# A gated matrix-memory block followed by a six-layer windowed-attention transformer

A Trainium2 kernel in raw Bass, and a series of changes to it. Each change is traced through the code, then its result is given.

The first block walks eight units of 512 columns: PE forms gate rows, scores and `mixed_values` in PSUM, DVE normalises the mix and adds it to `xtok`, and ACT supplies Square, Ln, Exp and copies. In each unit the steps on `ST[3]`, `hmix`, `psq` and `ST[5]` form one chain counted by `second_step`, with 24 increments per unit, while `first_step` counts six increments for the next unit's weights and scores. The normalised result is transposed by PE into `QKV[0]` and copied by ACT into `xT`; `QKV[0]` and `QKV[1]` also serve as score banks through `SCX`. A six-layer transformer with windowed attention and a gated feed-forward part then runs over `xT`. Order between engines, and between a write and a later read of it on one engine, comes from explicit semaphore waits.

## The inputs

The reference program's inputs, by name, type and shape:

~~~text
x: float32 [64, 64, 128]
ctx_1024: float32 [64, 64, 128]
L0_xattn_igate_kernel: float32 [384, 4]
L0_xattn_igate_bias: float32 [4]
L0_xattn_fgate_kernel: float32 [384, 4]
L0_xattn_fgate_bias: float32 [4]
L0_xattn_outnorm_scale: float32 [128]
L0_ffn_Wqkv: float32 [6, 128, 3072]
L0_ffn_q_scale: float32 [6, 64]
L0_ffn_k_scale: float32 [6, 64]
L0_ffn_Wo: float32 [6, 1024, 128]
L0_ffn_ln_g: float32 [6, 128]
L0_ffn_ln_b: float32 [6, 128]
L0_ffn_W1: float32 [6, 128, 682]
L0_ffn_b1: float32 [6, 682]
L0_ffn_W2: float32 [6, 341, 128]
L0_ffn_b2: float32 [6, 128]
~~~

## The kernel

This version passes the check below. Parts that the changes do not touch are left out, as marked.

~~~python
from contextlib import ExitStack
import numpy as np
import concourse.bass as bass
from concourse import mybir
F32 = mybir.dt.float32
F32R = mybir.dt.float32r
BF16 = mybir.dt.bfloat16
I32 = mybir.dt.int32
ALU = mybir.AluOpType
ACT = mybir.ActivationFunctionType
AX_X = mybir.AxisListType.X
NSEQ, S, D = 64, 64, 128
NPAIR = NSEQ // 2
TOK = 2 * S
NTOK = NSEQ * S
NTILE = NPAIR
NQUAD = NTILE // 2
DEPTH, HEADS, DH = 6, 16, 64
INNER = HEADS * DH
XH = 4
XD = D // XH
FF = 341
FCH = [128, 128, FF - 256]
WINDOW = 32
NVEC = 9
MASKED = -1.0e30
MAGIC = float(0x5F3759DF)
WCOL = [0, INNER, 512, INNER + 512, 2 * INNER, 2 * INNER + 512]
UNITS = 8
LSTEPS, GSTEPS, ASTEPS, BSTEPS, BNORM = 8, 4, 6, 24, 16
SSTEPS = 14
def constants():
    half = np.arange(0, DH, 2, dtype=np.float64)
    inv_freq = 1.0 / 10000.0 ** (half / DH)
    t = np.arange(S, dtype=np.float64)
    freqs = np.concatenate([t[:, None] * inv_freq[None]] * 2, -1)
    base = (half + 0.4 * DH) / (1.4 * DH)
    scale = np.concatenate([base[None] ** ((t - S // 2) / (WINDOW // 2))[:, None]] * 2, -1)
    sign = np.where(np.arange(DH) < DH // 2, -1.0, 1.0)[None]
    rot = np.stack([8 * np.cos(freqs) * scale, 8 * sign * np.sin(freqs) * scale,
                    np.cos(freqs) / scale, sign * np.sin(freqs) / scale], 1)
    rot = np.tile(rot, (2, 1, 1)).astype(np.float32).reshape(TOK, 4 * DH)
    i, j = np.arange(S)[:, None], np.arange(S)[None]
    band = np.where((j <= i) & (j >= i - WINDOW), 0.0, MASKED).astype(np.float32)
    band = np.tile(band, (2, 8))
    causal = np.tile(np.where(i <= j, 0.0, MASKED).astype(np.float32), (2, 1))
    return rot, band, causal
def transformer_program(nc, x, ctx_in, wgate, bgate, outnorm, wqkv, qscale, kscale, wo, w1, w2, vec,
                        rot_c, band_c, causal_c, out):
    with ExitStack() as stack:
        def sb(name, shape, dt=F32):
            return stack.enter_context(nc.sbuf_tensor(name, shape, dt))
        def bank(name):
            return stack.enter_context(nc.psum_tensor(name, [128, 512], F32))
        def sem(name):
            return stack.enter_context(nc.semaphore(name))
        QKV = [bank("qkv0"), bank("qkv1")]
        TP = [bank("tp0"), bank("tp1")]
        SC = [bank("sc0"), bank("sc1")]
        OT = [bank("ot0"), bank("ot1")]
        SCX = [SC[0], SC[1], QKV[0], QKV[1]]
# ... lines 62 to 128 left out
        gexp = sb("gexp", [128, 1024])
        hmix = sb("hmix", [128, 512])
        psq = sb("psq", [128, 512])
        psm = sb("psm", [128, 12, 16])
        ld_x, ld_ctx, ld_small = sem("ld_x"), sem("ld_ctx"), sem("ld_small")
        ld_wqkv, ld_wo, ld_ffn = sem("ld_wqkv"), sem("ld_wo"), sem("ld_ffn")
        stored = sem("stored")
        const_made, const_init = sem("const_made"), sem("const_init")
        small_ready = sem("small_ready")
        norm_step, gate_step, scan_step, first_step, second_step = map(
            sem, ("norm_step", "gate_step", "scan_step", "first_step", "second_step"))
        ctx_staged, kept, scored, staged, mixed = map(sem, ("ctx_staged", "kept", "scored", "staged", "mixed"))
        x1_mm, x1_kept = sem("x1_mm"), sem("x1_kept")
        qkv_mm, t_mm, s_mm, pt_mm, pv_mm, wo_mm = map(sem, ("qkv_mm", "t_mm", "s_mm", "pt_mm", "pv_mm", "wo_mm"))
        centre_mm, var_mm, w1_mm, w2_mm = map(sem, ("centre_mm", "var_mm", "w1_mm", "w2_mm"))
        qk_sq, qkv_evac, qkt_evac, e_exp, pt_evac, ot_evac = map(
            sem, ("qk_sq", "qkv_evac", "qkt_evac", "e_exp", "pt_evac", "ot_evac"))
        fsq_done, fln_done, frs_done, gelu_done, whi_done = map(
            sem, ("fsq_done", "fln_done", "frs_done", "gelu_done", "whi_done"))
        ss_red, newton, qn_ready, u_ready, s_max, s_sub, e_sum, e_inv = map(
            sem, ("ss_red", "newton", "qn_ready", "u_ready", "s_max", "s_sub", "e_sum", "e_inv"))
        resid, xs_half, xs_ready, fx_ready, fn_step, fxn_ready, h_ready, ffn_done = map(
            sem, ("resid", "xs_half", "xs_ready", "fx_ready", "fn_step", "fxn_ready", "h_ready", "ffn_done"))
        wlo_done, tabs_ready, vec_ready = sem("wlo_done"), sem("tabs_ready"), sem("vec_ready")
        t_done, rot_ready, pn_ready = sem("t_done"), sem("rot_ready"), sem("pn_ready")
        end_mm, end_add = sem("end_mm"), sem("end_add")
        ST = [psm[:, k, :] for k in range(12)]
        HALVES = (slice(0, 64), slice(64, 128))
        def bc(ap, n):
            return ap.unsqueeze(2).broadcast_to([ap.shape[0], ap.shape[1], n])
        def mid(ap, n):
            return ap.unsqueeze(1).broadcast_to([ap.shape[0], n, ap.shape[1]])
        def g3(ap, n):
            return ap.rearrange("p (a n) -> p a n", n=n)
        def views(k, width):
            cols = bass.ds(k * width, width) if not isinstance(k, int) else slice(k * width, k * width + width)
            return xT[0:64, cols], g3(xT[64:128, cols], S)[:, :, 0:S - 1]
        def late(t):
            return g3(t[64:128, :], S)[:, :, 1:S]
# ... lines 168 to 207 left out
        def _(pool):
# ... lines 209 to 217 left out
            def rotate(n, i, first=False):
                tab = tabs[:, (i % 2) * 2 * DH:(i % 2) * 2 * DH + DH]
                pool.wait_ge(qn_ready, 4 * n + i + 1)
                if not first:
                    pool.wait_ge(t_mm, 4 * n + i - 3)
                gps.tensor_tensor(g3(tr[:, i, :], DH), g3(qn[:, i, :], DH), mid(tab, 8), ALU.mult).then_inc(t_done, 1)
                pool.wait_ge(t_done, 4 * n + i + 1)
                pool.wait_ge(u_ready, 4 * n + i + 1)
                gps.tensor_tensor(tr[:, i, :], tr[:, i, :], ur[:, i, :], ALU.add).then_inc(rot_ready, 1)
            def normalise(m, g):
                pool.wait_ge(e_inv, 2 * m + g + 1)
                gps.tensor_tensor(g3(es[:, g, :], S), g3(es[:, g, :], S), bc(sinv[:, g, :], S),
                                  ALU.mult).then_inc(pn_ready, 1)
            def step(n, a=True, b=True, first=False):
                if b:
                    normalise(n - 1, 0)
                if a:
                    rotate(n, 0, first)
                    rotate(n, 1, first)
                if b:
                    normalise(n - 1, 1)
                if a:
                    rotate(n, 2, first)
                    rotate(n, 3, first)
# ... lines 242 to 248 left out
        def _(pe):
            mm = nc.tensor.matmul
            def carry_wait(col=0):
                mm(OT[0][:, col:col + 1], identb[:], identb[:, 0:1], start=True, stop=True)
            def stage_transposes(u, first=False):
                pe.wait_ge(norm_step, LSTEPS * u + LSTEPS)
                pe.wait_ge(ctx_staged, u + 1)
                if not first:
                    pe.wait_ge(kept, u)
                for bk, src in zip(TP, (st_x, st_c)):
                    for k in range(4):
                        last = nc.tensor.transpose(bk[:, k * 128:(k + 1) * 128], src[:, k * 128:(k + 1) * 128], ident[:])
                last.then_inc(gate_step, 1)
            def gate_products(u):
                pe.wait_ge(gate_step, GSTEPS * u + 2)
                for k in range(4):
                    mm(SC[0][:, 8 * k:8 * k + 8], st_xT[:, k * 128:(k + 1) * 128], wg[:, 0, :], start=True, stop=False)
                    last = mm(SC[0][:, 8 * k:8 * k + 8], st_cT[:, k * 128:(k + 1) * 128], wg_kv[:], start=False, stop=True)
                last.then_inc(gate_step, 1)
# ... lines 268 to 278 left out
            nc.tensor.transpose(TP[1][:, 0:128], gro[:, 3, :], ident[:])
            nc.tensor.transpose(TP[1][:, 128:256], gro[:, 6, :], ident[:]).then_inc(scan_step, 1)
            def gate_rows_and_scores(u, first=False):
                pe.wait_ge(first_step, ASTEPS * u + 1)
                for k in range(4):
                    for h in range(XH):
                        for b in range(2):
                            c = k * XH + h
                            o = (k % 2) * 256 + h * 64
                            last = mm(TP[k // 2][HALVES[b], o:o + 64], st_sel[:, c:c + 1].broadcast_to([128, 64]),
                                      gro[:, 5, 64 * b:64 * b + 64], start=True, stop=True)
                last.then_inc(first_step, 1)
                if not first:
                    pe.wait_ge(x1_kept, u - 1)
                for k in range(4):
                    for b in range(2):
                        for h in range(XH):
                            c = k * 128 + 64 * b
                            last = mm(SCX[h][HALVES[b], k * 64:k * 64 + 64], st_cT[32 * h:32 * h + 32, c:c + 64],
                                      st_xT[32 * h:32 * h + 32, c:c + 64], start=True, stop=True,
                                      tile_position=(32 * h, 64 * b))
                last.then_inc(scored, 1)
            def mixed_values(u):
                pe.wait_ge(first_step, ASTEPS * u + ASTEPS)
                pe.wait_ge(staged, u + 1)
                carry_wait()
                for k in range(4):
                    for h in range(XH):
                        for b in range(2):
                            c = k * XH + h
                            o = (k % 2) * 132 + h * 33
                            last = mm(OT[k // 2][HALVES[b], o:o + 33], gexp[HALVES[b], c * 64:(c + 1) * 64],
                                      st_v[HALVES[b], c, :], start=True, stop=True)
                last.then_inc(second_step, 1)
            def mixed_transposes(u, last_unit=False):
                pe.wait_ge(second_step, BSTEPS * u + BSTEPS + (0 if last_unit else 1))
                if last_unit:
                    pe.wait_ge(x1_kept, u)
                for k in range(4):
                    last = nc.tensor.transpose(QKV[0][:, k * 128:(k + 1) * 128], st_x[:, k * 128:(k + 1) * 128], ident[:])
                last.then_inc(x1_mm, 1)
            gate_rows_and_scores(0, first=True)
            mixed_values(0)
            gate_rows_and_scores(1, first=True)
            with pe.Fori(1, UNITS - 1) as u:
                mixed_values(u)
                mixed_transposes(u - 1)
                gate_rows_and_scores(u + 1)
            mixed_values(UNITS - 1)
            mixed_transposes(UNITS - 2)
            mixed_transposes(UNITS - 1, last_unit=True)
            def project(n, par, i, first=False, layer=None):
                if layer is not None:
                    pe.wait_ge(whi_done, 6 * layer + i + 1)
                    pe.wait_ge(wlo_done, 6 * layer + i + 1)
                if not first or i >= 2:
                    pe.wait_ge(qkv_evac, 6 * n + i - 1)
                bk = QKV[i % 2]
                xh, xl = (t[:, par * 128:(par + 1) * 128] for t in (xs_hi, xs_lo))
                wh, wl = (t[:, WCOL[i]:WCOL[i] + 512] for t in (w_hi, w_lo))
                mm(bk[:], xh, wh, start=True, stop=False)
                mm(bk[:], xh, wl, start=False, stop=False)
                mm(bk[:], xl, wh, start=False, stop=True).then_inc(qkv_mm, 1)
            def transposes(m, i, first):
                if not first and i in (0, 3):
                    pe.wait_ge(pt_evac, 2 * m - 1 + i // 3)
                if i >= 2:
                    pe.wait_ge(qkt_evac, 4 * m + i - 1)
                pe.wait_ge(rot_ready, 4 * m + i + 1)
                for k in range(4):
                    last = nc.tensor.transpose(TP[i % 2][:, k * 128:(k + 1) * 128], tr[:, i, k * 128:(k + 1) * 128], ident[:])
                last.then_inc(t_mm, 1)
# ... lines 351 to 367 left out
            def prob_transposes(m, g, b=True):
                if g == 1 and b:
                    pe.wait_ge(qkt_evac, 4 * m + 6)
                pe.wait_ge(pn_ready, 2 * m + g + 1)
                for k in range(4):
                    last = nc.tensor.transpose(TP[g][:, k * 128:(k + 1) * 128], es[:, g, k * 128:(k + 1) * 128], ident[:])
                last.then_inc(pt_mm, 1)
# ... lines 375 to 392 left out
            def out_product(w, L):
                pe.wait_ge(ld_wo, 16 * L + 16)
                pe.wait_ge(ot_evac, w + 1)
                for k in range(8):
                    last = mm(OT[0][:, 0:128], wo_s[:, k, :], oT[:, k, :], start=(k == 0), stop=(k == 7))
                last.then_inc(wo_mm, 1)
            def ffn_centre(f, scored):
                pe.wait_ge(s_sub, scored)
                pe.wait_ge(fx_ready, f + 1)
                mm(SC[1][:, 0:256], centring[:], fx[:], start=True, stop=True).then_inc(centre_mm, 1)
            def ffn_var(f):
                pe.wait_ge(fsq_done, f + 1)
                mm(SC[1][:, 256:512], ones[:], fsq[:], start=True, stop=True).then_inc(var_mm, 1)
            def ffn_up(f, L, t):
                pe.wait_ge(resid, t + 1)
                pe.wait_ge(ld_ffn, 32 * L + 32)
                pe.wait_ge(fxn_ready, f + 1)
                for bk, parts in ((OT[0], ((1, 0), (1, 1))), (OT[1], ((1, 2), (0, 2))), (TP[1], ((0, 0), (0, 1)))):
                    for k, (gate, c) in enumerate(parts):
                        o = gate * FF + c * 128
                        last = mm(bk[0:FCH[c], k * 256:(k + 1) * 256], w1_s[:, o:o + FCH[c]], fxn[:], start=True, stop=True)
                    last.then_inc(w1_mm, 1)
            def ffn_down(f, scored):
                pe.wait_ge(s_sub, scored)
                pe.wait_ge(h_ready, 3 * f + 3)
                for c in range(3):
                    last = mm(SC[0][:, 0:256], w2_s[0:FCH[c], c, :], fh[0:FCH[c], c, :], start=(c == 0), stop=(c == 2))
                last.then_inc(w2_mm, 1)
# ... lines 421 to 500 left out
        def _(act):
            fn = nc.scalar.activation
            EPS = cst[:, 0:1]
            ONE = cst[:, 1:2]
            act.wait_ge(const_made, 6)
            act.wait_ge(ld_ctx, 32)
            def exp_ln_tables():
                nc.scalar.preload_act_table_set("natural_log_exp_and_others")
            exp_ln_tables()
            def ln_square(step, base):
                act.wait_ge(step, base + 3)
                fn(psq[:], st_x[:], ACT.Square).then_inc(step, 1)
            def ln_rstd(step, base):
                act.wait_ge(step, base + 5)
                fn(ST[2][:, 0:4], ST[2][:, 0:4], ACT.Ln, bias=EPS, scale=1.0 / D).then_inc(step, 1)
                act.wait_ge(step, base + 6)
                fn(ST[2][:, 0:4], ST[2][:, 0:4], ACT.Exp, scale=-0.5).then_inc(step, 1)
            def to_products(u):
                act.wait_ge(gate_step, GSTEPS * u + 1)
                nc.scalar.copy(st_xT[:], TP[0][:])
                nc.scalar.copy(st_cT[:], TP[1][:]).then_inc(gate_step, 1)
            def keep(u):
                nc.scalar.copy(xlT[:, bass.ds(u * 512, 512)], TP[0][:])
                nc.scalar.copy(xT[:, bass.ds(u * 512, 512)], TP[1][:]).then_inc(kept, 1)
# ... lines 525 to 535 left out
            act.wait_ge(scan_step, 3)
            fn(gpk[:, 2, :], gpk[:, 2, :], ACT.Exp).then_inc(scan_step, 1)
            act.wait_ge(scan_step, 4)
            fn(gpk[:, 2, :], gpk[:, 2, :], ACT.Ln, bias=ONE).then_inc(scan_step, 1)
            act.wait_ge(scan_step, 13)
            nc.scalar.copy(a_tok[:], TP[1][:, 0:128])
            fn(em_tok[:], TP[1][:, 128:256], ACT.Exp).then_inc(scan_step, 1)
            def first_operands(u):
                act.wait_ge(first_step, ASTEPS * u)
                nc.scalar.copy(ST[7][:, 0:1], ident[:, 0:1])
                nc.scalar.copy(st_xT[:], xlT[:, bass.ds(u * 512, 512)])
                nc.scalar.copy(st_cT[:], xT[:, bass.ds(u * 512, 512)])
                nc.scalar.copy(st_a[:], a_tok[:, bass.ds(u * 16, 16)])
                nc.scalar.copy(st_sel[:], ident[:, bass.ds(u * 16, 16)]).then_inc(first_step, 1)
            def second_operands(u):
                nc.scalar.copy(st_v[:, :, 0:XD], g3(ctok[:, bass.ds(u * 512, 512)], XD))
                nc.scalar.copy(st_em[:], em_tok[:, bass.ds(u * 16, 16)]).then_inc(staged, 1)
            def weights_exp(u):
                act.wait_ge(first_step, ASTEPS * u + 4)
                fn(gexp[:], gexp[:], ACT.Exp).then_inc(first_step, 1)
            def second_part(u, meanwhile=None):
                base = BSTEPS * u
                act.wait_ge(second_step, base + 9)
                fn(psq[:], hmix[:], ACT.Square).then_inc(second_step, 1)
                if meanwhile is not None:
                    weights_exp(meanwhile)
                act.wait_ge(second_step, base + 11)
                fn(ST[5][:], ST[5][:], ACT.Ln, bias=EPS, scale=1.0 / XD).then_inc(second_step, 1)
                act.wait_ge(second_step, base + 12)
                fn(ST[5][:], ST[5][:], ACT.Exp, scale=-0.5).then_inc(second_step, 1)
                ln_square(second_step, base + BNORM)
                ln_rstd(second_step, base + BNORM)
            def keep_x1(u):
                act.wait_ge(x1_mm, u + 1)
                nc.scalar.copy(ST[9][:, 0:1], ident[:, 0:1])
                nc.scalar.copy(xT[:, bass.ds(u * 512, 512)], QKV[0][:]).then_inc(x1_kept, 1)
            act.wait_ge(scan_step, SSTEPS)
            nc.scalar.copy(st_xT[:], xlT[:, 0:512])
            nc.scalar.copy(st_cT[:], xT[:, 0:512])
            nc.scalar.copy(st_a[:], a_tok[:, 0:16])
            nc.scalar.copy(st_sel[:], ident[:, 0:16]).then_inc(first_step, 1)
            second_operands(0)
            weights_exp(0)
            first_operands(1)
            second_part(0, meanwhile=1)
            second_operands(1)
            with act.Fori(1, UNITS - 1) as u:
                first_operands(u + 1)
                keep_x1(u - 1)
                second_part(u, meanwhile=u + 1)
                second_operands(u + 1)
            keep_x1(UNITS - 2)
            second_part(UNITS - 1)
            keep_x1(UNITS - 1)
            def split_hi(L, i, first=False):
                if i == 0:
                    act.wait_ge(ld_wqkv, 16 * L + 16)
                if not first:
                    act.wait_ge(qkv_mm, 6 * NTILE * L - 5 + i)
                sl = slice(WCOL[i], WCOL[i] + 512)
                nc.scalar.copy(w_hi[:, sl], w_raw[:, sl]).then_inc(whi_done, 1)
            def stationary_hi(n, par, local, early=False):
                if not early:
                    act.wait_ge(qkv_mm, 6 * n - 6)
                    act.wait_ge(xs_ready, n - 1)
                lo, hi = views(local, 128)
                half = slice(par * 128, par * 128 + 128)
                nc.scalar.copy(xs_hi[0:64, half], lo)
                nc.scalar.copy(late(xs_hi[:, half]), hi).then_inc(xs_half, 1)
            def ffn_input(f, q):
                act.wait_ge(resid, 2 * f + 2)
                lo, hi = views(q, 256)
                nc.scalar.copy(fx[0:64, :], lo)
                nc.scalar.copy(late(fx), hi).then_inc(fx_ready, 1)
            def square_qk(n, i, first):
                act.wait_ge(qkv_mm, 6 * n + i + 1)
                if not first or i >= 2:
                    act.wait_ge(ss_red, 4 * n + i - 1)
                fn(sq[:, i % 2, :], QKV[i % 2][:], ACT.Square).then_inc(qk_sq, 1)
            def evacuate_qk(n, i, first):
                if not first:
                    act.wait_ge(qn_ready, 4 * n + i - 3)
                nc.scalar.copy(raw[:, i, :], QKV[i % 2][:]).then_inc(qkv_evac, 1)
            def evacuate_v(n, i, par, early):
                act.wait_ge(qkv_mm, 6 * n + i + 1)
                if not early and i == 4:
                    act.wait_ge(pv_mm, 2 * n - 2)
                nc.scalar.copy(vt[:, par, (i - 4) * 512:(i - 3) * 512], QKV[i % 2][:]).then_inc(qkv_evac, 1)
            def evacuate_t(m, i, first):
                act.wait_ge(t_mm, 4 * m + i + 1)
                if not first:
                    act.wait_ge(s_mm, 2 * m - 1 + i // 2)
                dst = (qT, kT)[i % 2]
                nc.scalar.copy(dst[:, i // 2, :, :].rearrange("p k n -> p (k n)"), TP[i % 2][:]).then_inc(qkt_evac, 1)
            def exponent(m, g):
                act.wait_ge(s_sub, 2 * m + g + 1)
                fn(es[:, g, :], es[:, g, :], ACT.Exp).then_inc(e_exp, 1)
            def evacuate_pt(m, g, first):
                act.wait_ge(pt_mm, 2 * m + g + 1)
                if not first:
                    act.wait_ge(pv_mm, 2 * m - 1 + g)
                nc.scalar.copy(pT[:, g, :, :].rearrange("p k n -> p (k n)"), TP[g][:]).then_inc(pt_evac, 1)
            def evacuate_ot(m, first):
                act.wait_ge(pv_mm, 2 * m + 2)
                if not first:
                    act.wait_ge(wo_mm, m)
                for s in range(2):
                    last = nc.scalar.copy(oT[:, :, s * 64:s * 64 + 64], g3(OT[s][:], 64))
                last.then_inc(ot_evac, 1)
            def ffn_square(f):
                act.wait_ge(centre_mm, f + 1)
                fn(fsq[:], SC[1][:, 0:256], ACT.Square).then_inc(fsq_done, 1)
            def ffn_rstd(f):
                act.wait_ge(var_mm, f + 1)
                fn(fln[:], SC[1][:, 256:512], ACT.Ln, bias=EPS).then_inc(fln_done, 1)
                act.wait_ge(fln_done, f + 1)
                fn(frs[:], fln[:], ACT.Exp, scale=-0.5).then_inc(frs_done, 1)
            def ffn_gelu(f, L):
                act.wait_ge(vec_ready, L + 1)
                for c in range(3):
                    if c != 1:
                        act.wait_ge(w1_mm, 3 * f + 1 + c // 2)
                    src = OT[0][:, c * 256:(c + 1) * 256] if c < 2 else OT[1][0:FCH[2], 0:256]
                    fn(fh[0:FCH[c], c, :], src, ACT.Gelu, bias=vecs[0:FCH[c], 6 + c:7 + c]).then_inc(gelu_done, 1)
            def step(n, par, L, a=True, b=True, c=True, up=None, first=False, b_first=False, c_first=False,
                     early=False, split=None, nxt=None, up_q=None):
                m, t = n - 1, n - 2
                def hi(*chunks):
                    if split is not None:
                        for i in chunks:
                            split_hi(split, i, first)
# ... lines 667 to 716 left out
            act.wait_ge(small_ready, 1)
            act.wait_ge(x1_kept, UNITS)
            stationary_hi(0, 0, 0, early=True)
            step(0, 0, 0, b=False, c=False, first=True, early=True, split=0, nxt=1)
# ... lines 721 to 744 left out
        def _(dve):
            v = nc.vector
            tt, ts, stt = v.tensor_tensor, v.tensor_scalar, v.scalar_tensor_tensor
            v.memset(xs_hi[:].bitcast(F32), 0.0)
            v.memset(xs_lo[:].bitcast(F32), 0.0)
            v.memset(fx[:], 0.0)
            v.memset(gro[:, 7, :], 0.0).then_inc(const_made, 1)
            dve.wait_ge(ld_small, 16 * 13)
            dve.wait_ge(const_made, 6)
            v.tensor_copy(band[:], band_f[:])
            v.tensor_copy(identb[:], ident[:])
            tt(centring[:], ident[:], ones[:], ALU.subtract)
            v.tensor_copy(vecs[:], vecs_all[:, 0:NVEC]).then_inc(vec_ready, 1)
            tt(tabs[:], rot_base[:], scales[:, 0, :, :].rearrange("p a b -> p (a b)"), ALU.mult).then_inc(tabs_ready, 1)
            tt(wg_kv[:], wg[:, 1, :], wg[:, 2, :], ALU.add).then_inc(small_ready, 1)
            def ln_sums(step, base, xs, free=None):
                if base is not None:
                    dve.wait_ge(step, base)
                    v.memset(ST[8][:, 0:1], 0.0)
                else:
                    base = 0
                v.tensor_reduce(ST[0][:, 0:4], g3(xs, D), AX_X, ALU.add).then_inc(step, 1)
                dve.wait_ge(step, base + 1)
                ts(ST[1][:, 0:4], ST[0][:, 0:4], 1.0 / D, None, ALU.mult).then_inc(step, 1)
                dve.wait_ge(step, base + 2)
                if free is not None:
                    dve.wait_ge(*free)
                    v.memset(ST[8][:, 0:1], 0.0)
                tt(g3(st_x[:], D), g3(xs, D), bc(ST[1][:, 0:4], D), ALU.subtract).then_inc(step, 1)
                dve.wait_ge(step, base + 4)
                v.tensor_reduce(ST[2][:, 0:4], g3(psq[:], D), AX_X, ALU.add).then_inc(step, 1)
            def ln_scale(step, base):
                dve.wait_ge(step, base + 7)
                tt(g3(st_x[:], D), g3(st_x[:], D), bc(ST[2][:, 0:4], D), ALU.mult).then_inc(step, 1)
            def keep_gates(u):
                dve.wait_ge(gate_step, GSTEPS * u + 3)
                ts(gtok[:, bass.ds(u * 4, 4), :], g3(SC[0][:, 0:32], 8), 1.0, None, ALU.mult).then_inc(gate_step, 1)
            dve.wait_ge(ld_x, 32)
            ln_sums(norm_step, None, xtok[:, 0:512])
            ln_scale(norm_step, 0)
            with dve.Fori(0, UNITS - 1) as u:
                ln_sums(norm_step, LSTEPS * u + LSTEPS, xtok[:, bass.ds(u * 512 + 512, 512)], free=(gate_step, GSTEPS * u + 1))
                ln_scale(norm_step, LSTEPS * u + LSTEPS)
                keep_gates(u)
            keep_gates(UNITS - 1)
            dve.wait_ge(gate_step, UNITS * GSTEPS)
            tt(g3(gpk[:, 0, :], XH), gtok[:, :, 0:4], mid(bg[:, 0:4], NPAIR), ALU.add)
            tt(g3(gpk[:, 1, :], XH), gtok[:, :, 4:8], mid(bg[:, 4:8], NPAIR), ALU.add).then_inc(scan_step, 1)
            dve.wait_ge(scan_step, 1)
            ts(gpk[:, 2, :], gpk[:, 1, :], -1.0, None, ALU.mult).then_inc(scan_step, 1)
            dve.wait_ge(scan_step, 2)
            tt(gpk[:, 2, :], gpk[:, 2, :], gpk[:, 1, :], ALU.min).then_inc(scan_step, 1)
            dve.wait_ge(scan_step, 5)
            stt(gpk[:, 3, :], gpk[:, 1, :], 0.0, gpk[:, 2, :], ALU.min, ALU.subtract).then_inc(scan_step, 1)
# ... lines 799 to 804 left out
            dve.wait_ge(scan_step, 9)
            tt(gro[:, 3, :], gro[:, 1, :], gro[:, 2, :], ALU.subtract).then_inc(scan_step, 1)
            dve.wait_ge(scan_step, 10)
            for sl in HALVES:
# ... lines 809 to 811 left out
            ts(gro[:, 5, :], gro[:, 4, :], -1.0, None, ALU.mult)
            stt(gro[:, 6, :], gro[:, 2, :], -1.0, gro[:, 4, :], ALU.mult, ALU.subtract).then_inc(scan_step, 1)
            def log_weights(u):
                base = ASTEPS * u
                dve.wait_ge(first_step, base + 2)
                for k in range(2):
                    last = tt(g3(gexp[:, k * 512:(k + 1) * 512], S), g3(TP[k][:], S), bc(st_a[:, k * 8:(k + 1) * 8], S), ALU.add)
                last.then_inc(first_step, 1)
                dve.wait_ge(first_step, base + 3)
                stt(g3(gexp[:], S), g3(gexp[:], S), 0.0, mid(causal[:], 16), ALU.min, ALU.add).then_inc(first_step, 1)
            def weighted_scores(u):
                dve.wait_ge(first_step, ASTEPS * u + 5)
                dve.wait_ge(scored, u + 1)
                for h in range(XH):
                    e = gexp[:].rearrange("p (k h s) -> p k h s", k=4, h=XH)[:, :, h, :]
                    last = stt(e, g3(SCX[h][:, 0:256], S), float(XD) ** -0.5, e, ALU.mult, ALU.mult)
                last.then_inc(first_step, 1)
            def second_part(u, following=None, first=False):
                base = BSTEPS * u
                dve.wait_ge(second_step, base + 1)
                for k in range(2):
                    last = ts(ST[3][:, k * 8:(k + 1) * 8], g3(OT[k][:, 0:264], 33)[:, :, 32], -1.0, None, ALU.mult)
                last.then_inc(second_step, 1)
                dve.wait_ge(second_step, base + 2)
                for k in range(2):
                    last = tt(ST[3][:, k * 8:(k + 1) * 8], g3(OT[k][:, 0:264], 33)[:, :, 32], ST[3][:, k * 8:(k + 1) * 8], ALU.max)
                last.then_inc(second_step, 1)
                dve.wait_ge(second_step, base + 3)
                tt(ST[3], ST[3], st_em[:], ALU.max).then_inc(second_step, 1)
                dve.wait_ge(second_step, base + 4)
                ts(ST[3], ST[3], 1e-6, None, ALU.add).then_inc(second_step, 1)
                dve.wait_ge(second_step, base + 5)
                v.reciprocal(ST[3], ST[3]).then_inc(second_step, 1)
                dve.wait_ge(second_step, base + 6)
                for k in range(2):
                    last = tt(g3(hmix[:, k * 256:(k + 1) * 256], XD), g3(OT[k][:, 0:264], 33)[:, :, 0:32],
                              bc(ST[3][:, k * 8:(k + 1) * 8], XD), ALU.mult)
                last.then_inc(second_step, 1)
                dve.wait_ge(second_step, base + 7)
                v.tensor_reduce(ST[4], g3(hmix[:], XD), AX_X, ALU.add).then_inc(second_step, 1)
                dve.wait_ge(second_step, base + 8)
                ts(ST[4], ST[4], 1.0 / XD, None, ALU.mult).then_inc(mixed, 1)
                dve.wait_ge(mixed, u + 1)
                tt(g3(hmix[:], XD), g3(hmix[:], XD), bc(ST[4], XD), ALU.subtract).then_inc(second_step, 1)
                if following is not None:
                    log_weights(following)
                dve.wait_ge(second_step, base + 10)
                v.tensor_reduce(ST[5], g3(psq[:], XD), AX_X, ALU.add).then_inc(second_step, 1)
                dve.wait_ge(second_step, base + 13)
                tt(g3(hmix[:], XD), g3(hmix[:], XD), bc(ST[5], XD), ALU.mult).then_inc(second_step, 1)
                dve.wait_ge(second_step, base + 14)
                tt(g3(hmix[:], D), g3(hmix[:], D), mid(onorm[:], 4), ALU.mult).then_inc(second_step, 1)
                x1 = xtok[:, bass.ds(u * 512, 512)]
                dve.wait_ge(second_step, base + 15)
                tt(x1, x1, hmix[:], ALU.add).then_inc(second_step, 1)
                if following is not None:
                    weighted_scores(following)
                ln_sums(second_step, base + BNORM, x1, free=None if first else (x1_mm, u))
                ln_scale(second_step, base + BNORM)
            log_weights(0)
            weighted_scores(0)
            second_part(0, following=1, first=True)
            with dve.Fori(1, UNITS - 1) as u:
                second_part(u, following=u + 1)
            second_part(UNITS - 1)
            def split_lo(L, *chunks):
                for i in chunks:
                    dve.wait_ge(whi_done, 6 * L + i + 1)
                    sl = slice(WCOL[i], WCOL[i] + 512)
                    tt(w_lo[:, sl], w_raw[:, sl], w_hi[:, sl].bitcast(F32), ALU.subtract).then_inc(wlo_done, 1)
            def stationary_lo(n, par, local):
                dve.wait_ge(xs_half, n + 1)
                lo, hi = views(local, 128)
                half = slice(par * 128, par * 128 + 128)
                tt(xs_lo[0:64, half], lo, xs_hi[0:64, half].bitcast(F32), ALU.subtract)
                tt(late(xs_lo[:, half]), hi, late(xs_hi[:, half].bitcast(F32)), ALU.subtract).then_inc(xs_ready, 1)
            def sum_squares(n, i, first):
                dve.wait_ge(qk_sq, 4 * n + i + 1)
                if i == 0 and not first:
                    dve.wait_ge(newton, 12 * n)
                v.tensor_reduce(ss[:, 8 * i:8 * i + 8], g3(sq[:, i % 2, :], DH), AX_X, ALU.add).then_inc(ss_red, 1)
            def norm_op(n, k, first):
                y, a, b = nwt[:, 0, :], nwt[:, 1, :], nwt[:, 2, :]
# ... lines 895 to 910 left out
            def unit_qk(n, i, first):
                if i == 0:
                    dve.wait_ge(newton, 12 * n + 12)
                    dve.wait_ge(qkv_evac, 6 * n + 4)
                if i == 0 and not first:
                    dve.wait_ge(t_done, 4 * n)
                tt(g3(qn[:, i, :], DH), g3(raw[:, i, :], DH), bc(rinv[:, 8 * i:8 * i + 8], DH), ALU.mult).then_inc(qn_ready, 1)
            def sine_qk(n, i, first):
                dve.wait_ge(qn_ready, 4 * n + i + 1)
                if i == 0 and not first:
                    dve.wait_ge(rot_ready, 4 * n)
                o = (2 * (i % 2) + 1) * DH
                swapped = qn[:, i, :].rearrange("p (h t d) -> p h t d", t=2, d=32)[:, :, ::-1, :]
                tab = tabs[:, o:o + DH].rearrange("p (t d) -> p t d", t=2).unsqueeze(1).broadcast_to([128, 8, 2, 32])
                tt(ur[:, i, :].rearrange("p (h t d) -> p h t d", t=2, d=32), swapped, tab, ALU.mult).then_inc(u_ready, 1)
            def row_max(m, g):
                dve.wait_ge(s_mm, 2 * m + g + 1)
                v.tensor_reduce(smax[:, g, :], g3(SC[g][:], S), AX_X, ALU.max).then_inc(s_max, 1)
            def row_shift(m, g, first):
                dve.wait_ge(s_max, 2 * m + g + 1)
                if not first:
                    dve.wait_ge(pt_mm, 2 * m + g - 1)
                tt(g3(es[:, g, :], S), g3(SC[g][:], S), bc(smax[:, g, :], S), ALU.subtract).then_inc(s_sub, 1)
            def row_sum(m, g):
                dve.wait_ge(e_exp, 2 * m + g + 1)
                v.tensor_reduce(ssum[:, g, :], g3(es[:, g, :], S), AX_X, ALU.add).then_inc(e_sum, 1)
            def row_inverse(m, g, first):
                dve.wait_ge(e_sum, 2 * m + g + 1)
                if not first:
                    dve.wait_ge(pn_ready, 2 * m + g - 1)
                v.reciprocal(sinv[:, g, :], ssum[:, g, :]).then_inc(e_inv, 1)
            def residual(w, local):
                dve.wait_ge(wo_mm, w + 1)
                cols = bass.ds(local * 128, 128) if not isinstance(local, int) else slice(local * 128, local * 128 + 128)
                tt(xT[:, cols], OT[0][:, 0:128], xT[:, cols], ALU.add).then_inc(resid, 1)
            def ffn_scale(f):
                dve.wait_ge(frs_done, f + 1)
                tt(fxn[:], SC[1][:, 0:256], frs[:], ALU.mult).then_inc(fn_step, 1)
            def ffn_gain(f):
                dve.wait_ge(fn_step, f + 1)
                ts(fxn[:], fxn[:], vecs[:, 0:1], vecs[:, 1:2], ALU.mult, ALU.add).then_inc(fxn_ready, 1)
            def ffn_hidden(f):
                for c in (0, 1, 2):
                    dve.wait_ge(gelu_done, 3 * f + c + 1)
                    if c == 0:
                        dve.wait_ge(w1_mm, 3 * f + 3)
                    rows = slice(0, FCH[c])
                    src = TP[1][rows, c * 256:(c + 1) * 256] if c < 2 else OT[1][rows, 256:512]
                    stt(fh[rows, c, :], src, vecs[rows, 3 + c:4 + c], fh[rows, c, :], ALU.add, ALU.mult).then_inc(h_ready, 1)
            def ffn_residual(f, q):
                dve.wait_ge(w2_mm, f + 1)
                cols = bass.ds(q * 256, 256) if not isinstance(q, int) else slice(q * 256, q * 256 + 256)
                stt(xT[:, cols], SC[0][:, 0:256], vecs[:, 2:3], xT[:, cols], ALU.add, ALU.add).then_inc(ffn_done, 1)
            def new_tables(L, n):
                dve.wait_ge(t_done, 4 * n)
                tt(tabs[:], rot_base[:], scales[:, bass.ds(L, 1), :, :].rearrange("p o a b -> p (o a b)"),
                   ALU.mult).then_inc(tabs_ready, 1)
                dve.wait_ge(tabs_ready, L + 1)
            def step(n, par, a=True, b=True, w=None, up=None, down=None, down_q=None, nxt=None, first=False, b_first=False,
                     tables=None):
                m = n - 1
                def norm_ops(*ops):
                    if a:
                        for k in ops:
                            norm_op(n, k, first)
# ... lines 976 to 1036 left out
                if a:
                    sine_qk(n, 2, first)
                    sine_qk(n, 3, first)
            dve.wait_ge(x1_kept, UNITS)
            dve.wait_ge(tabs_ready, 1)
            stationary_lo(0, 0, 0)
# ... lines 1043 to 1049 left out
            with dve.Fori(1, DEPTH) as L:
# ... lines 1051 to 1055 left out
                dve.wait_ge(ffn_done, g)
                ts(vecs[:], vecs_all[:, bass.ds(L * NVEC, NVEC)], 1.0, None, ALU.mult).then_inc(vec_ready, 1)
                with dve.Fori(2, NQUAD) as q:
                    n, g = NTILE * L + 2 * q, NQUAD * L + q
# ... lines 1060 to 1068 left out
            for k in range(UNITS):
                dve.wait_ge(end_mm, k + 1)
                sl = slice(k * 512, (k + 1) * 512)
                tt(xtok[:, sl], QKV[k % 2][:], xtok[:, sl], ALU.add).then_inc(end_add, 1)
_ARRAYS = ["x", "ctx", "wgate", "bgate", "outnorm", "wqkv", "qscale", "kscale", "wo", "w1", "w2", "vec", "rot", "band", "causal"]
def kernel(**inputs):
# ... lines 1075 to 1100 left out
    for name in _ARRAYS:
        arr = _np.ascontiguousarray(a[name])
        arrays[f"in_{name}"] = arr
        args.append(nc.dram_tensor(f"in_{name}", arr.shape, _mybir.dt.from_np(arr.dtype), kind="ExternalInput").ap())
    args.append(nc.dram_tensor("out_x", (NTOK, D), _mybir.dt.float32, kind="ExternalOutput").ap())
# ... lines 1106 to 1109 left out
~~~

## The check

Each version is built for the chip and then run in the instruction-level simulator with its race detector on. The run must end, and the outputs must be finite and agree with the reference within bounds. A version can fail by a data race (a PSUM bank conflict among them), a semaphore race, a deadlock, NaN or inf, wrong values, a read of memory that it has not written, or a refusal by the build. The simulator fills memory that was never written with NaN and refuses most reads of bytes that still belong to an earlier tile.

## Change 1, to the kernel above

~~~diff
--- before.py
+++ after.py
@@ -563,6 +563,8 @@
                 fn(ST[5][:], ST[5][:], ACT.Ln, bias=EPS, scale=1.0 / XD).then_inc(second_step, 1)
                 act.wait_ge(second_step, base + 12)
                 fn(ST[5][:], ST[5][:], ACT.Exp, scale=-0.5).then_inc(second_step, 1)
+                if meanwhile is not None:
+                    second_operands(meanwhile)
                 ln_square(second_step, base + BNORM)
                 ln_rstd(second_step, base + BNORM)
             def keep_x1(u):
@@ -578,12 +580,10 @@
             weights_exp(0)
             first_operands(1)
             second_part(0, meanwhile=1)
-            second_operands(1)
             with act.Fori(1, UNITS - 1) as u:
                 first_operands(u + 1)
                 keep_x1(u - 1)
                 second_part(u, meanwhile=u + 1)
-                second_operands(u + 1)
             keep_x1(UNITS - 2)
             second_part(UNITS - 1)
             keep_x1(UNITS - 1)
@@ -832,17 +832,17 @@
                 for k in range(2):
                     last = ts(ST[3][:, k * 8:(k + 1) * 8], g3(OT[k][:, 0:264], 33)[:, :, 32], -1.0, None, ALU.mult)
                 last.then_inc(second_step, 1)
-                dve.wait_ge(second_step, base + 2)
+                dve.wait_ge(second_step, base + 1)
                 for k in range(2):
                     last = tt(ST[3][:, k * 8:(k + 1) * 8], g3(OT[k][:, 0:264], 33)[:, :, 32], ST[3][:, k * 8:(k + 1) * 8], ALU.max)
                 last.then_inc(second_step, 1)
+                dve.wait_ge(second_step, base + 2)
+                tt(ST[3], ST[3], st_em[:], ALU.max).then_inc(second_step, 1)
                 dve.wait_ge(second_step, base + 3)
-                tt(ST[3], ST[3], st_em[:], ALU.max).then_inc(second_step, 1)
+                ts(ST[3], ST[3], 1e-6, None, ALU.add).then_inc(second_step, 1)
                 dve.wait_ge(second_step, base + 4)
-                ts(ST[3], ST[3], 1e-6, None, ALU.add).then_inc(second_step, 1)
+                v.reciprocal(ST[3], ST[3]).then_inc(second_step, 1)
                 dve.wait_ge(second_step, base + 5)
-                v.reciprocal(ST[3], ST[3]).then_inc(second_step, 1)
-                dve.wait_ge(second_step, base + 6)
                 for k in range(2):
                     last = tt(g3(hmix[:, k * 256:(k + 1) * 256], XD), g3(OT[k][:, 0:264], 33)[:, :, 0:32],
                               bc(ST[3][:, k * 8:(k + 1) * 8], XD), ALU.mult)
~~~

The change issues second_operands(meanwhile) inside ACT's second_part, before ln_square, and lowers by one the DVE waits on second_step from the ST[3] maximum to the first hmix product. Two things are to be checked: whether each lowered wait is met only after the preceding write of ST[3] has completed, and whether the next unit's mixed_values, released by staged, raises second_step only after the current unit's steps.

In `mixed_values`, PE's `last.then_inc(second_step, 1)` leaves base + 1. The two `ts` writes of `ST[3]` leave base + 2, raised by the k = 1 write. The `ALU.max` pair that reads `ST[3]` back now waits for base + 1, which DVE had already passed before it issued those writes. So no wait orders the k = 0 maximum after the k = 0 write of columns 0:8. The Trainium skill's VectorE page states that the drain between instructions does not make a same-engine read-after-write safe. The later waits are short too: the reciprocal passes at base + 4, while the 1e-6 addition leaves base + 5.

`staged` now rises after the Exp that leaves base + 13. PE's other gate, `first_step`, is completed by `weighted_scores(following)`, issued just after the x1 addition that leaves base + 16. PE's increment for the next unit can therefore make 17, the count by which `ln_sums` recognises its `ST[0]` reduction. This is a second fault, but the `ST[3]` read races first, at the start of unit 0.

Verdict: it fails with a data race.

Result: the version failed with a data race.

~~~text
RaceCondition: Single-core race (core 0)
READ(psm) without proper synchronization with prior op WRITE(psm) which is DVE instruction #93, but this READ is only synchronized with DVE instructions through #92.
Prior Instruction I-4755 : DVE TensorScalarPtr wait:S[second_step]>=1 out=[dt.float32@psm_set+48:[[192, 128], [1, 8]]] in=[dt.float32@ot0_set+32:[[512, 128], [33, 8]], -1] op0=AluOpType.mult reverse0=False op1=AluOpType.bypass reverse1=False apply_transpose=False is_tensor_scalar_addr=False is_scalar_tensor_tensor=False is_tensor_tensor_scan=False negate_second_output=False 
Current Instruction I-4758 : DVE TensorTensor wait:S[second_step]>=1 out=[dt.float32@psm_set+48:[[192, 128], [1, 8]]] in=[dt.float32@ot0_set+32:[[512, 128], [33, 8]], dt.float32@psm_set+48:[[192, 128], [1, 8]]] op=AluOpType.max 
~~~

## Change 2, to the kernel above

~~~diff
--- before.py
+++ after.py
@@ -563,6 +563,8 @@
                 fn(ST[5][:], ST[5][:], ACT.Ln, bias=EPS, scale=1.0 / XD).then_inc(second_step, 1)
                 act.wait_ge(second_step, base + 12)
                 fn(ST[5][:], ST[5][:], ACT.Exp, scale=-0.5).then_inc(second_step, 1)
+                if meanwhile is not None:
+                    second_operands(meanwhile)
                 ln_square(second_step, base + BNORM)
                 ln_rstd(second_step, base + BNORM)
             def keep_x1(u):
@@ -578,12 +580,10 @@
             weights_exp(0)
             first_operands(1)
             second_part(0, meanwhile=1)
-            second_operands(1)
             with act.Fori(1, UNITS - 1) as u:
                 first_operands(u + 1)
                 keep_x1(u - 1)
                 second_part(u, meanwhile=u + 1)
-                second_operands(u + 1)
             keep_x1(UNITS - 2)
             second_part(UNITS - 1)
             keep_x1(UNITS - 1)
@@ -847,22 +847,22 @@
                     last = tt(g3(hmix[:, k * 256:(k + 1) * 256], XD), g3(OT[k][:, 0:264], 33)[:, :, 0:32],
                               bc(ST[3][:, k * 8:(k + 1) * 8], XD), ALU.mult)
                 last.then_inc(second_step, 1)
+                dve.wait_ge(second_step, base + 6)
+                v.tensor_reduce(ST[4], g3(hmix[:], XD), AX_X, ALU.add).then_inc(second_step, 1)
                 dve.wait_ge(second_step, base + 7)
-                v.tensor_reduce(ST[4], g3(hmix[:], XD), AX_X, ALU.add).then_inc(second_step, 1)
-                dve.wait_ge(second_step, base + 8)
                 ts(ST[4], ST[4], 1.0 / XD, None, ALU.mult).then_inc(mixed, 1)
                 dve.wait_ge(mixed, u + 1)
                 tt(g3(hmix[:], XD), g3(hmix[:], XD), bc(ST[4], XD), ALU.subtract).then_inc(second_step, 1)
                 if following is not None:
                     log_weights(following)
-                dve.wait_ge(second_step, base + 10)
+                dve.wait_ge(second_step, base + 9)
                 v.tensor_reduce(ST[5], g3(psq[:], XD), AX_X, ALU.add).then_inc(second_step, 1)
+                dve.wait_ge(second_step, base + 12)
+                tt(g3(hmix[:], XD), g3(hmix[:], XD), bc(ST[5], XD), ALU.mult).then_inc(second_step, 1)
                 dve.wait_ge(second_step, base + 13)
-                tt(g3(hmix[:], XD), g3(hmix[:], XD), bc(ST[5], XD), ALU.mult).then_inc(second_step, 1)
-                dve.wait_ge(second_step, base + 14)
                 tt(g3(hmix[:], D), g3(hmix[:], D), mid(onorm[:], 4), ALU.mult).then_inc(second_step, 1)
                 x1 = xtok[:, bass.ds(u * 512, 512)]
-                dve.wait_ge(second_step, base + 15)
+                dve.wait_ge(second_step, base + 14)
                 tt(x1, x1, hmix[:], ALU.add).then_inc(second_step, 1)
                 if following is not None:
                     weighted_scores(following)
~~~

The change issues second_operands(meanwhile) inside ACT's second_part, before ln_square, and lowers by one the DVE waits on second_step from the ST[4] reduction to the x1 addition, except the mixed wait. Two things are to be checked: whether each lowered wait still follows the producer of hmix, psq or ST[5], and whether the next unit's mixed_values raises second_step only after the current unit's steps.

The reciprocal of `ST[3]` leaves `second_step` at base + 6. The two products that write `hmix` both start from that count, and the k = 1 product raises it to base + 7. The `tensor_reduce` into `ST[4]` reads all 512 columns of `hmix` and now waits for base + 6, already passed before the products were issued. The reduction is therefore unordered against the writes of `hmix`, and in-order issue on DVE supplies no such order. The remaining waits name the wrong step as well: the `ST[5]` reduction passes at base + 9, the count of the subtraction, while ACT's Square of `hmix` into `psq` leaves base + 10.

`staged` now rises after the Exp of `ST[5]`, and `weighted_scores(following)` is issued right after the x1 addition, the unit's sixteenth increment. With both gates open, PE's `mixed_values` for the next unit can raise `second_step` to base + 17 in place of the `ST[0]` reduction in `ln_sums`. That second fault needs count 16; the `hmix` read in unit 0 races at count 6.

Verdict: it fails with a data race.

Result: the version failed with a data race.

~~~text
RaceCondition: Single-core race (core 0)
READ(hmix) without proper synchronization with prior op WRITE(hmix) which is DVE instruction #100, but this READ is only synchronized with DVE instructions through #99.
Prior Instruction I-4767 : DVE TensorTensor wait:S[second_step]>=6 out=[dt.float32@hmix_set:[[512, 128], [1, 256]]] in=[dt.float32@ot0_set:[[512, 128], [33, 8], [1, 32]], dt.float32@psm_set+48:[[192, 128], [1, 8], [0, 32]]] op=AluOpType.mult 
Current Instruction I-4770 : DVE TensorReduce wait:S[second_step]>=6 out=[dt.float32@psm_set+64:[[192, 128], [1, 16]]] in=[dt.float32@hmix_set:[[512, 128], [32, 16], [1, 32]]] op=AluOpType.add axis=AxisListType.X  update:S[second_step]++1
~~~

## Change 3, to the kernel above

~~~diff
--- before.py
+++ after.py
@@ -555,14 +555,16 @@
                 fn(gexp[:], gexp[:], ACT.Exp).then_inc(first_step, 1)
             def second_part(u, meanwhile=None):
                 base = BSTEPS * u
-                act.wait_ge(second_step, base + 9)
+                act.wait_ge(second_step, base + 8)
                 fn(psq[:], hmix[:], ACT.Square).then_inc(second_step, 1)
                 if meanwhile is not None:
                     weights_exp(meanwhile)
+                act.wait_ge(second_step, base + 10)
+                fn(ST[5][:], ST[5][:], ACT.Ln, bias=EPS, scale=1.0 / XD).then_inc(second_step, 1)
                 act.wait_ge(second_step, base + 11)
-                fn(ST[5][:], ST[5][:], ACT.Ln, bias=EPS, scale=1.0 / XD).then_inc(second_step, 1)
-                act.wait_ge(second_step, base + 12)
                 fn(ST[5][:], ST[5][:], ACT.Exp, scale=-0.5).then_inc(second_step, 1)
+                if meanwhile is not None:
+                    second_operands(meanwhile)
                 ln_square(second_step, base + BNORM)
                 ln_rstd(second_step, base + BNORM)
             def keep_x1(u):
@@ -578,12 +580,10 @@
             weights_exp(0)
             first_operands(1)
             second_part(0, meanwhile=1)
-            second_operands(1)
             with act.Fori(1, UNITS - 1) as u:
                 first_operands(u + 1)
                 keep_x1(u - 1)
                 second_part(u, meanwhile=u + 1)
-                second_operands(u + 1)
             keep_x1(UNITS - 2)
             second_part(UNITS - 1)
             keep_x1(UNITS - 1)
~~~

The change lowers by one ACT's second_step waits before the Square of hmix and the Ln and Exp of ST[5], and issues second_operands(meanwhile) before ln_square. Two things are to be checked: whether the next unit's mixed_values, released by staged, raises second_step only after the current unit's steps, and whether each lowered wait is met only once DVE or ACT has finished writing its operand.

`BSTEPS` stays 24 and `mixed_values` still raises `second_step`. Its gates for the next unit are `staged`, which now rises before `ln_square`, and the sixth `first_step` increment from `weighted_scores(following)`, issued after the x1 addition, which makes base + 16. PE's increment can then make base + 17, which `ln_sums` takes for its `ST[0]` reduction. The next unit's increment is not held behind the current unit's steps.

An earlier fault lies in the lowered waits. The `ST[4]` reduction leaves base + 8, and the in-place `ALU.subtract` on `hmix` leaves base + 9. ACT's Square of `hmix` now passes at base + 8. The subtraction's own wait is on `mixed`, which DVE's own scaling of `ST[4]` raises, so nothing orders DVE's write of `hmix` against ACT's read of the same 512 columns. `psq` can receive squares of uncentred values. The Ln is also released at base + 10, while the `ST[5]` reduction leaves base + 11. Unit 0 reaches the `hmix` race at count 8, before either of the others.

Verdict: it fails with a data race.

Result: the version failed with a data race.

~~~text
RaceCondition: Single-core race (core 0)
WRITE(hmix) without proper synchronization with prior op READ(hmix) which is Activation instruction #81, but this WRITE is only synchronized with Activation instructions through #75.
Prior Instruction I-3159 : ACT Activation wait:S[second_step]>=8 out=[dt.float32@psq_set:[[512, 128], [1, 512]]] in=[dt.float32@hmix_set:[[512, 128], [1, 512]], 0, 1, 0] func=ActivationFunctionType.Square  update:S[second_step]++1
Current Instruction I-4774 : DVE TensorTensor wait:S[mixed]>=1 out=[dt.float32@hmix_set:[[512, 128], [1, 512]]] in=[dt.float32@hmix_set:[[512, 128], [1, 512]], dt.float32@psm_set+64:[[192, 128], [1, 16], [0, 32]]] op=AluOpType.subtract  update:S[second_step]++1
~~~

## Change 4, to the kernel above

~~~diff
--- before.py
+++ after.py
@@ -27,7 +27,7 @@
 MAGIC = float(0x5F3759DF)
 WCOL = [0, INNER, 512, INNER + 512, 2 * INNER, 2 * INNER + 512]
 UNITS = 8
-LSTEPS, GSTEPS, ASTEPS, BSTEPS, BNORM = 8, 4, 6, 24, 16
+LSTEPS, GSTEPS, ASTEPS, BSTEPS, BNORM = 8, 4, 6, 23, 15
 SSTEPS = 14
 def constants():
     half = np.arange(0, DH, 2, dtype=np.float64)
@@ -138,7 +138,7 @@
         norm_step, gate_step, scan_step, first_step, second_step = map(
             sem, ("norm_step", "gate_step", "scan_step", "first_step", "second_step"))
         ctx_staged, kept, scored, staged, mixed = map(sem, ("ctx_staged", "kept", "scored", "staged", "mixed"))
-        x1_mm, x1_kept = sem("x1_mm"), sem("x1_kept")
+        mixed_mm, x1_mm, x1_kept = sem("mixed_mm"), sem("x1_mm"), sem("x1_kept")
         qkv_mm, t_mm, s_mm, pt_mm, pv_mm, wo_mm = map(sem, ("qkv_mm", "t_mm", "s_mm", "pt_mm", "pv_mm", "wo_mm"))
         centre_mm, var_mm, w1_mm, w2_mm = map(sem, ("centre_mm", "var_mm", "w1_mm", "w2_mm"))
         qk_sq, qkv_evac, qkt_evac, e_exp, pt_evac, ot_evac = map(
@@ -309,9 +309,9 @@
                             o = (k % 2) * 132 + h * 33
                             last = mm(OT[k // 2][HALVES[b], o:o + 33], gexp[HALVES[b], c * 64:(c + 1) * 64],
                                       st_v[HALVES[b], c, :], start=True, stop=True)
-                last.then_inc(second_step, 1)
+                last.then_inc(mixed_mm, 1)
             def mixed_transposes(u, last_unit=False):
-                pe.wait_ge(second_step, BSTEPS * u + BSTEPS + (0 if last_unit else 1))
+                pe.wait_ge(second_step, BSTEPS * u + BSTEPS)
                 if last_unit:
                     pe.wait_ge(x1_kept, u)
                 for k in range(4):
@@ -555,14 +555,16 @@
                 fn(gexp[:], gexp[:], ACT.Exp).then_inc(first_step, 1)
             def second_part(u, meanwhile=None):
                 base = BSTEPS * u
-                act.wait_ge(second_step, base + 9)
+                act.wait_ge(second_step, base + 8)
                 fn(psq[:], hmix[:], ACT.Square).then_inc(second_step, 1)
                 if meanwhile is not None:
                     weights_exp(meanwhile)
+                act.wait_ge(second_step, base + 10)
+                fn(ST[5][:], ST[5][:], ACT.Ln, bias=EPS, scale=1.0 / XD).then_inc(second_step, 1)
                 act.wait_ge(second_step, base + 11)
-                fn(ST[5][:], ST[5][:], ACT.Ln, bias=EPS, scale=1.0 / XD).then_inc(second_step, 1)
-                act.wait_ge(second_step, base + 12)
                 fn(ST[5][:], ST[5][:], ACT.Exp, scale=-0.5).then_inc(second_step, 1)
+                if meanwhile is not None:
+                    second_operands(meanwhile)
                 ln_square(second_step, base + BNORM)
                 ln_rstd(second_step, base + BNORM)
             def keep_x1(u):
@@ -578,12 +580,10 @@
             weights_exp(0)
             first_operands(1)
             second_part(0, meanwhile=1)
-            second_operands(1)
             with act.Fori(1, UNITS - 1) as u:
                 first_operands(u + 1)
                 keep_x1(u - 1)
                 second_part(u, meanwhile=u + 1)
-                second_operands(u + 1)
             keep_x1(UNITS - 2)
             second_part(UNITS - 1)
             keep_x1(UNITS - 1)
@@ -828,41 +828,41 @@
                 last.then_inc(first_step, 1)
             def second_part(u, following=None, first=False):
                 base = BSTEPS * u
-                dve.wait_ge(second_step, base + 1)
+                dve.wait_ge(mixed_mm, u + 1)
                 for k in range(2):
                     last = ts(ST[3][:, k * 8:(k + 1) * 8], g3(OT[k][:, 0:264], 33)[:, :, 32], -1.0, None, ALU.mult)
                 last.then_inc(second_step, 1)
-                dve.wait_ge(second_step, base + 2)
+                dve.wait_ge(second_step, base + 1)
                 for k in range(2):
                     last = tt(ST[3][:, k * 8:(k + 1) * 8], g3(OT[k][:, 0:264], 33)[:, :, 32], ST[3][:, k * 8:(k + 1) * 8], ALU.max)
                 last.then_inc(second_step, 1)
+                dve.wait_ge(second_step, base + 2)
+                tt(ST[3], ST[3], st_em[:], ALU.max).then_inc(second_step, 1)
                 dve.wait_ge(second_step, base + 3)
-                tt(ST[3], ST[3], st_em[:], ALU.max).then_inc(second_step, 1)
+                ts(ST[3], ST[3], 1e-6, None, ALU.add).then_inc(second_step, 1)
                 dve.wait_ge(second_step, base + 4)
-                ts(ST[3], ST[3], 1e-6, None, ALU.add).then_inc(second_step, 1)
+                v.reciprocal(ST[3], ST[3]).then_inc(second_step, 1)
                 dve.wait_ge(second_step, base + 5)
-                v.reciprocal(ST[3], ST[3]).then_inc(second_step, 1)
-                dve.wait_ge(second_step, base + 6)
                 for k in range(2):
                     last = tt(g3(hmix[:, k * 256:(k + 1) * 256], XD), g3(OT[k][:, 0:264], 33)[:, :, 0:32],
                               bc(ST[3][:, k * 8:(k + 1) * 8], XD), ALU.mult)
                 last.then_inc(second_step, 1)
+                dve.wait_ge(second_step, base + 6)
+                v.tensor_reduce(ST[4], g3(hmix[:], XD), AX_X, ALU.add).then_inc(second_step, 1)
                 dve.wait_ge(second_step, base + 7)
-                v.tensor_reduce(ST[4], g3(hmix[:], XD), AX_X, ALU.add).then_inc(second_step, 1)
-                dve.wait_ge(second_step, base + 8)
                 ts(ST[4], ST[4], 1.0 / XD, None, ALU.mult).then_inc(mixed, 1)
                 dve.wait_ge(mixed, u + 1)
                 tt(g3(hmix[:], XD), g3(hmix[:], XD), bc(ST[4], XD), ALU.subtract).then_inc(second_step, 1)
                 if following is not None:
                     log_weights(following)
-                dve.wait_ge(second_step, base + 10)
+                dve.wait_ge(second_step, base + 9)
                 v.tensor_reduce(ST[5], g3(psq[:], XD), AX_X, ALU.add).then_inc(second_step, 1)
+                dve.wait_ge(second_step, base + 12)
+                tt(g3(hmix[:], XD), g3(hmix[:], XD), bc(ST[5], XD), ALU.mult).then_inc(second_step, 1)
                 dve.wait_ge(second_step, base + 13)
-                tt(g3(hmix[:], XD), g3(hmix[:], XD), bc(ST[5], XD), ALU.mult).then_inc(second_step, 1)
-                dve.wait_ge(second_step, base + 14)
                 tt(g3(hmix[:], D), g3(hmix[:], D), mid(onorm[:], 4), ALU.mult).then_inc(second_step, 1)
                 x1 = xtok[:, bass.ds(u * 512, 512)]
-                dve.wait_ge(second_step, base + 15)
+                dve.wait_ge(second_step, base + 14)
                 tt(x1, x1, hmix[:], ALU.add).then_inc(second_step, 1)
                 if following is not None:
                     weighted_scores(following)
~~~

The change gives mixed_values its own semaphore mixed_mm, renumbers the second_step waits with BSTEPS 23 and BNORM 15, and issues second_operands(meanwhile) before ln_square. Two things are to be checked: whether every second_step wait on PE, ACT and DVE matches the count its producer leaves, and whether all reads of st_v and st_em for the current unit are finished when second_operands rewrites them.

`mixed_values` now raises only `mixed_mm`, and DVE opens unit u on `dve.wait_ge(mixed_mm, u + 1)`. DVE's six steps on `ST[3]` and `hmix` leave base + 1 to base + 6, the `ST[4]` reduction 7 and the subtraction 8. ACT's Square waits 8 and leaves 9, the `ST[5]` reduction leaves 10, Ln waits 10, Exp waits 11 and leaves 12. Two multiplies and the x1 addition reach 15, which is `BNORM`. The normalisation adds eight: 23, which is `BSTEPS`. Each wait equals its predecessor's count, and `mixed_transposes` waits 23u + 23, the unit's last count. An early `mixed_values` cannot disturb this chain.

`st_v` is read by PE's matmuls, and the increment of `mixed_mm` sits on the last of them; the TensorE page of the Trainium skill says matmuls complete in program order. `st_em` is read by the maximum that leaves base + 3. ACT issues `second_operands(meanwhile)` behind an Exp that waited for base + 11, a count reached only through `mixed_mm` and base + 3. Both operands are free when rewritten.

Verdict: it passes the check.

Result: the version passed the check.
